# A change to a kernel

A Trainium2 kernel in raw Bass. Each change is traced through the code before it is run; then its result is given, and at the end why.

## The inputs

From the reference program:

~~~python
kernel_name = 'mk_decoder_postln_d1_seqx_r4_f1f54d'
~~~

The reference program's inputs, by name, type and shape:

~~~text
x: float32 [2, 512, 1024]
ctx_4096: float32 [2, 1024, 1024]
L0_attn_qkv_w: float32 [12288, 1024]
L0_attn_out_w: float32 [1024, 4096]
L0_attn_gate_w: float32 [4096, 1024]
L0_attn_norm_w: float32 [4096]
L0_xattn_x1_scale: float32 [1]
L0_xattn_x1_zp: float32 [1]
L0_xattn_x2_scale: float32 [1]
L0_xattn_x2_zp: float32 [1]
L0_ffn_up: float32 [16, 64, 256]
L0_ffn_down: float32 [16, 256, 64]
L0_ffn_perm: int32 [1024]
~~~

## The kernel

This version passes the check below. Parts that the changes do not touch are left out, as marked.

~~~python
import concourse.bass as bass
from concourse import mybir
from contextlib import ExitStack
F32 = mybir.dt.float32
F16 = mybir.dt.float16
BF16 = mybir.dt.bfloat16
I32 = mybir.dt.int32
ALU = mybir.AluOpType
ACT = mybir.ActivationFunctionType
P = 128
B, S, D = 2, 512, 1024
KT = D // P
ST = S // P
H, HD = 32, 128
GH = 2
NG = H // GH
HT = S // 2
CTX = 1024
FH, FD, FM = 16, 64, 256
FP = FH * FD // P
HALF = 512
W_SCALE = 64.0
G_SCALE = 1.0 / 16.0
EPS = 1e-5
Q_MAX = 255.0
Q_MID = 128.0
ROUND = 1.5 * 2.0 ** 23
LAYER_IDX, N_LAYERS = 1, 32
NSTAGE = 5
NH = 8
POOL_SUMS = (0, 2, 4)
QT = KT // 2
BLK = QT * P
PRODUCTS = {1: (0, 0, 0), 2: (1, 1, 0), 3: (6, 3, 1), 4: (3, 6, 2), 5: (2, 2, 1), 6: (4, 4, 1), 7: (5, 5, 2)}
UNITS = (0, 1, 2, 3)
LAST_UNITS = (0, 2, 1, 3)
AHEAD = 2
LAG = 3
BEHIND = 3
STAGGER = (1, 1)
SCORE_GROUPS = ((0,), (1, 3), (2,))
S_OFF = {0: 0, 1: S, 3: 2 * S - P, 2: 2 * S}
N_SCORES = sum(S - P * j for j in range(ST))
SEMAPHORES = (
    ["const_in", "ones_set", "quant_set", "x_hi", "x_lo", "w_hi", "w_lo", "sig", "silu", "qkv_hi", "qkv_lo",
     "gate_sig", "score_mm", "decayed", "s_hi", "s_lo", "attend_mm", "sq", "gated", "g_hi", "g_lo", "ssq", "out_mm",
     "acc", "ctx_scaled", "ctx_clamped", "row_mm", "row", "norm_mm", "norm_var", "norm_eps", "norm_rstd",
     "resid", "stats", "aggr", "var_eps", "rstd", "shift", "normed", "q1_scaled", "q1_clamped", "q1_n", "q1_tmm",
     "q1_t", "rsum_mm", "rsum", "rowed", "x_mm", "x_acc", "t_mm", "t_copy", "ffn_in", "up_mm", "gelu", "down_mm", "y", "sum_act", "sum1", "sq_pool", "sum2", "sq_last", "total_mm", "mean", "mean2", "var", "var_c",
     "inv", "rs", "y_sub", "y_pool", "y_mul", "stored", "bits_set", "x_t1", "x_t3", "x_t2", "x_t4", "pair_sum",
     "prod_mm", "seeded", "p7_copied", "u3", "c22", "v_mm", "v_copied", "v_sub"]
    + ["stashed", "stash_out"] + [f"ctx_in{b}" for b in range(B)] + [f"pair_in{i}" for i in range(2)] + [f"v_turned{r}" for r in range(GH * 2)] + [f"xm_in{i}" for i in range(4)]
    + [f"raw_in{i}" for i in range(NSTAGE)] + [f"raw_out{i}" for i in range(NSTAGE)]
    + [f"decay_in{i}" for i in range(2)]
    + [f"gathered{b}_{p}" for b in range(B) for p in range(FP)]
)
HELD = ("held", 0)
class Ring:
    def __init__(self, slots, free_at):
        self.slots, self.free_at, self.at = list(slots), free_at, 0
    def take(self):
        assert any(self.free_at[slot] is not HELD for slot in self.slots)
        while self.free_at[self.slots[self.at]] is HELD:
            self.at = (self.at + 1) % len(self.slots)
        slot, self.at = self.slots[self.at], (self.at + 1) % len(self.slots)
        token, self.free_at[slot] = self.free_at[slot], HELD
        return slot, slot, token
    def give(self, slot, token):
        self.free_at[slot] = token
    def join(self, other):
        self.slots += other.slots
class Plan:
    def __init__(self):
        self.steps, self.value = [], {}
        self.bank_free = [None] * 8
        self.ring, self.main_ring, self.aring = (Ring(r, self.bank_free) for r in (range(3), range(3, 7), range(7, 8)))
        self.raw = Ring(range(NSTAGE), [None] * NSTAGE)
# ... lines 78 to 100 left out
    def tick(self, name, by=1):
        self.value[name] = self.value.get(name, 0) + by
        return name, self.value[name]
    def add(self, kind, **fields):
        fields["kind"] = kind
        self.steps.append(fields)
        return fields
    def load(self, b, s):
        i, slot, free = self.raw.take()
        self.add("load", b=b, s=s, slot=slot, free=free)
        return i, self.tick(f"raw_in{slot}", 16)
    def load_ffn_weights(self, free):
        for name in ("up", "down"):
            self.add("ffn_load", name=name, free=free)
            self.ffn_w = self.tick("ffn_in", 16)
    def stash_scale(self):
        item = self.stash = self.unsplit.pop(0)
        self.add("stash_scale", slot=item["slot"], landed=item["landed"])
        item["scaled"] = self.tick("ctx_scaled")
    def stash_round(self):
        item = self.stash
        _, b, i = item["what"]
        clamped = self.tick("ctx_clamped")
        self.add("stash_round", b=b, i=i, slot=item["slot"], scaled=item["scaled"], clamped=clamped,
                 done=self.tick("stashed"))
        self.pair_slot_free[item["slot"]] = self.tick("stash_out", 16)
    def load_ctx(self, b, free):
        for i in range(2):
            self.add("ctx_load", b=b, i=i, free=free[i], stashed=("stash_out", self.value["stash_out"]))
            self.ctx_done[b] = self.tick(f"ctx_in{b}", 16)
    def load_pair(self, what):
        slot = self.loads % 2
        self.loads += 1
        self.add("pair_load", what=what, slot=slot, free=self.pair_slot_free[slot])
        landed = self.tick(f"pair_in{slot}", 16)
        self.unsplit.append(dict(what=what, slot=slot, landed=landed))
# ... lines 137 to 144 left out
        ready = (item["landed"], item["s1"], item["s4"])[part]
# ... lines 146 to 170 left out
        free = {1: self.bank_free[0], 7: self.bank_free[2], 2: self.t_seeded, 6: self.t_seeded, 5: self.t_u3,
                4: self.t_u3, 3: self.t_c22}[i]
# ... lines 173 to 180 left out
    def seed(self):
        self.add("seed", mm=self.t_mm[1], free=self.bank_free[1])
        self.t_seeded = self.tick("seeded")
    def copy_p7(self):
        self.add("copy_p7", mm=self.t_mm[7], free=self.s7_free)
        self.t_p7 = self.tick("p7_copied")
    def add_u3(self):
        self.add("u3", mm=self.t_mm[6], p7=self.t_p7)
        self.t_u3 = self.tick("u3")
    def add_c22(self):
        self.add("c22", mm=self.t_mm[5])
        self.t_c22 = self.tick("c22")
    def result(self, r):
        place, sign = ((0, 1.0), (1, 1.0), (2, -1.0), (None, -1.0))[r]
        return self.t_c22 if r == 3 else self.t_mm[(2, 3, 4)[r]], place, sign
    def release(self, place, token):
        if place is None:
            self.s7_free = token
        else:
            self.bank_free[place] = token
    def gate_out(self, r):
        done, place, sign = self.result(r)
        self.add("gate_out", r=r, done=done, place=place, sign=sign, free=self.gate_free[r // 2])
        self.gate_done[r // 2] = self.tick("gate_sig")
        self.release(place, self.gate_done[r // 2])
    def silu(self, done, place, sign, dst, dst_free):
        gi = self.sig_at % 2
        self.sig_at += 1
        st = self.add("silu", done=done, place=place, sign=sign, gi=gi, sig_free=self.sig_free[gi], sig=self.tick("sig"),
                      silu=self.tick("silu"), dst=dst, free=dst_free, hi=self.tick("qkv_hi"))
        self.sig_free[gi] = st["silu"]
        return self.tick("qkv_lo")
    def qk_out(self, which, r):
        done, place, sign = self.result(r)
        lo = self.silu(done, place, sign, (which, r), self.qk_free)
        self.release(place, lo)
        self.qk_done[(which, r // 2)] = lo
    def v_out(self, r):
        done, place, sign = self.result(r)
        lo = self.silu(done, place, sign, ("v_unit", r), self.s_free if r == 0 else self.vo_free)
        self.release(place, lo)
        self.add("v_turn", r=r, ready=lo, free=max(self.v_hl_free))
        self.v_turned[r] = self.tick(f"v_turned{r}", 16)
        if r == 0:
            self.s_free = self.v_turned[r]
        if r == 1:
            self.v_done = [[self.v_turned[2:], self.v_turned[:2]] for _ in range(B)]
    def begin_v(self, b):
        (_, bank0, free0), (_, bank1, free1) = self.main_ring.take(), self.main_ring.take()
        return dict(b=b, banks=(bank0, bank1), free=(free0, free1), mm=[None, None])
    def part_v(self, v, part):
        b, half, x = v["b"], part % 2, (0, 2, 1, 3)[part]
        met = x in self.x_block_met
        self.x_block_met.add(x)
        before = (v["free"][0], v["free"][1], v.get("copied"), v.get("sub"))[part]
# ... lines 236 to 246 left out
        else:
            v["mm"][half] = self.vo_free = mm
    def end_v(self, v, half):
        bank = v["banks"][half]
        done = self.silu(v["mm"][half], bank, 1.0, ("v", v["b"], half), self.v_hl_free[v["b"]])
        self.v_done[v["b"]] = [[done]] * GH
        self.main_ring.give(bank, done)
    def values(self, b):
        v = self.begin_v(b)
        self.part_v(v, 0)
        self.part_v(v, 1)
        self.part_v(v, 2)
        self.end_v(v, 0)
        self.part_v(v, 3)
        self.end_v(v, 1)
    def scores(self, n, unit):
        h, b = n * GH + unit // 2, unit % 2
        st = self.add("scores", h=h, b=b, qk=max(self.qk_done[("q", unit // 2)], self.qk_done[("k", unit // 2)]),
                      s_free=self.s_free, decay=self.decay_ready[h % 2], parts=[])
        for _ in SCORE_GROUPS:
# ... lines 267 to 274 left out
    def attend(self, n, unit):
        h, b = n * GH + unit // 2, unit % 2
        i, bank, free = self.aring.take()
        gi = self.sig_at % 2
        self.sig_at += 1
        st = self.add("attend", h=h, b=b, bank=bank, free=free, s=self.s_ready, v=self.v_done[b][h % GH], gi=gi,
                      mm=self.tick("attend_mm"), sq_free=self.sig_free[gi], sq=self.tick("sq"),
                      gate=self.gate_done[h % GH], gated=self.tick("gated"), g_free=self.g_free[b],
                      hi=self.tick("g_hi"), ssq_before=self.ssq_done)
# ... lines 284 to 288 left out
        self.ssq_done = self.sig_free[gi] = self.tick("ssq")
    def out(self, n, b, s, half):
        i, bank, free = self.main_ring.take()
        st = self.add("out", n=n, b=b, s=s, half=half, bank=bank, free=free, w=self.vo_ready[1] if n < NG - 1 else self.late_ready,
                      gated=max(self.g_done[(i, b)] for i in range(GH)), mm=self.tick("out_mm"),
                      before=self.acc_done.get((b, s, half)))
        self.acc_done[(b, s, half)] = self.tick("acc")
        self.main_ring.give(bank, self.acc_done[(b, s, half)])
        self.g_free[b] = st["mm"]
        if n < NG - 1:
            self.vo_free = st["mm"]
    def load_decay(self, h):
        slot = h % 2
        self.add("decay", h=h, free=self.decay_free[slot])
        self.decay_ready[slot] = self.tick(f"decay_in{slot}", 16)
    def x_split(self, block):
        self.add("x_split", block=block, hi=self.tick("x_hi"))
        self.x_block[block] = self.tick("x_lo")
    def context_row(self, b):
        st = self.add("context_row", b=b, ready=self.ctx_done[b], row_free=self.row_free, parts=[])
        for _ in range(2):
            i, bank, free = self.ring.take()
            part = dict(bank=bank, free=free, mm=self.tick("row_mm"))
            self.row_done[b] = self.tick("row")
            self.ring.give(i, self.row_done[b])
            st["parts"].append(part)
    def norm(self, s, b, ready):
        self.add("stats", b=b, s=s, ready=ready, stats=self.tick("stats"), aggr=self.tick("aggr"),
                 eps=self.tick("var_eps"), rstd=self.tick("rstd"))
        yield None
        st = self.add("normalise", b=b, s=s, rstd=("rstd", self.steps_rstd(b, s)), shift=self.tick("shift"))
        yield self.tick("normed")
    def steps_rstd(self, b, s):
        return next(st["rstd"][1] for st in reversed(self.steps) if st["kind"] == "stats" and (st["b"], st["s"]) == (b, s))
    def rows_tile(self, b, s):
        i, bank, free = self.ring.take()
        st = self.add("row_scale", b=b, s=s, bank=bank, free=free, ssq=self.ssq_done, mm=self.tick("norm_mm"),
                      var=self.tick("norm_var"))
        rs = self.tick("norm_rstd")
        self.ring.give(i, st["var"])
        j, landed = self.load(b, s)
        yield
        st = self.add("residual", b=b, s=s, slot=j, rs=rs, landed=landed, acc=self.acc_done[(b, s, 1)])
        done = self.tick("resid")
        self.raw.give(j, done)
        for x1 in self.norm(s, b, done):
            yield
        j, slot, free = self.raw.take()
        st = self.add("quantise", b=b, s=s, slot=slot, free=free, x=x1, scaled=self.tick("q1_scaled"),
                      clamped=self.tick("q1_clamped"), dst_free=self.q1n_free[(b, s % 2)])
        q1n = self.tick("q1_n")
        self.raw.give(j, q1n)
        yield
        i, bank, free = self.ring.take()
        st = self.add("q1_transpose", b=b, s=s, bank=bank, free=free, q1n=q1n, mm=self.tick("q1_tmm"),
                      dst_free=self.q1t_free[(b, s % 2)])
        self.q1n_free[(b, s % 2)] = st["mm"]
        q1t = self.tick("q1_t")
        self.ring.give(i, q1t)
        yield
        while self.row_done[b] is None:
            yield
        i, bank, free = self.ring.take()
        st = self.add("row_sum", b=b, s=s, bank=bank, free=free, q1t=q1t, ctx=self.ctx_done[b],
                      mm=self.tick("rsum_mm"), rsum=self.tick("rsum"), row=self.row_done[b])
        self.ring.give(i, st["rsum"])
        rowed = self.tick("rowed")
        st = self.add("ctx_product", b=b, s=s, rowed=rowed, parts=[])
        for _ in range(2):
            i, bank, free = self.ring.take()
            part = dict(bank=bank, free=free, mm=self.tick("x_mm"))
            done = self.tick("x_acc")
            self.ring.give(i, done)
            st["parts"].append(part)
        self.q1t_free[(b, s % 2)] = part["mm"]
        for x2 in self.norm(s, b, done):
            yield
        j, slot, free = self.raw.take()
        st = self.add("x2_store", b=b, s=s, slot=slot, free=free, x2=x2, parts=[])
        for _ in range(2):
            i, bank, bfree = self.ring.take()
            part = dict(bank=bank, free=bfree, mm=self.tick("t_mm"), copy=self.tick("t_copy"))
            self.ring.give(i, part["copy"])
            st["parts"].append(part)
        stored = self.tick(f"raw_out{slot}", 16)
        self.raw.give(j, stored)
        self.x2_stored[b].append(stored)
        self.x2_over[b] = part["mm"]
# ... lines 377 to 393 left out
        to_sum, to_total, totals, done = [], [], [], []
# ... lines 395 to 441 left out
        def total():
            if not to_total:
                return
            i, p, y, sq = to_total.pop(0)
            first, last = not totals, p == FP - 1
            if first:
                totals.extend(self.ring.take() for _ in range(2))
            self.add("total", b=b, p=p, i=i, y=y, sq=sq, first=first, last=last, banks=[t[1] for t in totals],
                     free=[t[2] for t in totals] if first else [None, None], sums=list(self.sum_free[b]))
            done[:] = self.tick("total_mm"), self.tick("total_mm")
            self.sq_last_free[i] = done[1]
# ... lines 453 to 464 left out
        st = self.add("last_stats", b=b, banks=[t[1] for t in totals], sum1=done[0], sum2=done[1],
                      mean=self.tick("mean"), mean2=self.tick("mean2"), var=self.tick("var"), var_c=self.tick("var_c"),
                      inv=self.tick("inv"))
# ... lines 468 to 491 left out
    def load_next():
        if items:
            plan.load_pair(items.pop())
    def split_pair(part):
        if plan.unsplit and plan.unsplit[0]["what"][0] in ("gate", "q", "k", "vt"):
            plan.split_pair(part)
            if part == 2:
                load_next()
    def split_vo():
        plan.split_vo(0)
        plan.split_vo(1)
        load_next()
    def stash():
        plan.stash_scale()
        plan.stash_round()
        load_next()
    def x_load(block):
        plan.add("x_load", block=block)
        plan.tick(f"xm_in{block}", 16)
    def x_sum(name):
        plan.add(name)
        plan.tick(name)
# ... lines 514 to 546 left out
    def product_pair(kind, n, slots, order=(1, 7, 2, 6, 5, 4, 3)):
        def out(r):
            if kind == "v":
                plan.v_out(r)
            elif kind != "gate":
                plan.qk_out(kind, r)
        def fill(place):
            for f in slots.get(place, ()):
                f()
        fill("start")
        met = set()
# ... lines 558 to 574 left out
        def score(i):
            return lambda: plan.scores(n - 1, UNITS[i])
        def attend(i):
            return lambda: plan.attend(n - 1, UNITS[i])
        def out(*js):
            return [lambda j=j: plan.out(n - 1, j // 8, j // 2 % 4, j % 2) for j in js]
        def part(i):
            return lambda: split_pair(i)
        def value(b):
            return lambda: plan.values(b)
        def gate(r):
            return lambda: plan.gate_out(r)
        def end_v(b, half):
            return lambda: plan.end_v(vs[b], half)
# ... lines 589 to 649 left out
def final_part(plan):
    n = NG - 1
    products_over = plan.t_mm[3]
    for slot in range(NSTAGE):
        plan.raw.free_at[slot] = plan.tmp_free if slot == 4 else plan.pair_slot_free[slot // 2]
    late = plan.unsplit[0]["slot"]
    def out(n, *js):
        for j in js:
            plan.out(n, j // 8, j // 2 % 4, j % 2)
    def run(*phases, until):
        done = set()
        while not until(done):
            for phase, steps in phases:
                for _ in range(steps):
                    if phase not in done and not until(done):
                        try:
                            next(phase)
                        except StopIteration:
                            done.add(phase)
    def some(phase, steps):
        for _ in range(steps):
            next(phase, None)
    plan.split_vo(0)
    plan.split_vo(1)
    for slot in (2 * late, 2 * late + 1):
        plan.raw.free_at[slot] = plan.pair_slot_free[late]
# ... lines 676 to 707 left out
    for _ in range(FP):
# ... lines 709 to 717 left out
def make_plan():
    plan = Plan()
    main_part(plan)
    final_part(plan)
    return plan
class Chip:
    def __init__(self, nc, stack, dram):
        def sb(name, shape, dt):
            return stack.enter_context(nc.sbuf_tensor(name, shape, dt))
        self.dram = dram
        self.sem = {n: stack.enter_context(nc.semaphore(n)) for n in SEMAPHORES}
        self.xb = sb("x_blocks", [P, 7, 2, QT, S], F16)
        self.acc = [sb(f"acc{b}", [P, ST, D], F32) for b in range(B)]
# ... lines 731 to 744 left out
        self.ident32 = sb("ident32", [P, P], F32)
        self.ident16 = sb("ident16", [P, P], BF16)
        self.ones32 = sb("ones32", [P, P], F32)
        self.ones16 = sb("ones16", [P, P], BF16)
        self.perm_sb = sb("perm_sb", [P, KT], I32)
        self.quant_sb = sb("quant_sb", [P, 4], F32)
        self.qc = sb("quant_consts", [P, 8], F32)
        self.neg_half = sb("neg_half", [P, ST], F32)
        self.stats = sb("stats", [P, B * ST, 2, 6], F32)
        self.small = sb("small", [P, B * ST, 8], F32)
        self.x2p = [a[:, :, :].rearrange("p t d -> p (t d)").rearrange("p (k s) -> p k s", k=KT) for a in self.acc]
        block = [self.xb[:, i].rearrange("p n k s -> p (n k s)") for i in range(7)]
        self.ctx_block = [[block[2 * b + i].bitcast(BF16) for i in range(2)] for b in range(B)]
        self.ctx_q = [[block[2 * b + k // 4].bitcast(BF16)[:, k % 4 * D:(k % 4 + 1) * D] for k in range(KT)]
                      for b in range(B)]
        ffn = self.wp[:, :, :, :, :].rearrange("p w n c m -> p (w n c m)").bitcast(F32)
        self.up_sb, self.down_sb = (ffn[:, i * 2 * D:(i + 1) * 2 * D] for i in range(2))
        self.vo_late = block[4].rearrange("p (n m) -> p n m", n=2)
        raw_flat = self.raw_pair[:, :, :, :].rearrange("p w c m -> p (w c m)")
        self.raw = [raw_flat[:, i * D:(i + 1) * D] for i in range(4)]
# ... lines 765 to 773 left out
        self.q1_n = [[self.gates[:, b, i].bitcast(BF16) for i in range(2)] for b in range(B)]
# ... lines 775 to 781 left out
        self.banks = [stack.enter_context(nc.psum_tensor(f"bank{i}", [P, HALF], F32)) for i in range(8)]
# ... lines 783 to 799 left out
    def pair_blocks(self, part, slot, wp):
        blocks = (slice(0, 2), slice(2, 4), slice(4, 7))[part]
        src = self.sums_pair[:, :] if part == 2 else self.raw_pair[:, slot, blocks]
        return src.rearrange("p c m -> p (c m)"), [self.wp[:, wp, n, blocks].rearrange("p c m -> p (c m)")
                                                    for n in range(2)]
    def stash_of(self, slot):
        raw = self.raw_pair[:, slot].rearrange("p c m -> p (c m)").rearrange("p (k d) -> p k d", k=2)
        return raw, raw.bitcast(BF16)[:, :, 0:D]
    def vo_part(self, part, slot, late):
        src = self.raw_pair[:, slot, 2 * part:2 * part + 2].rearrange("p c m -> p (c m)")
        dst = self.vo_late if late else self.vo
        return src, [dst[:, n, part * D:(part + 1) * D] for n in range(2)]
    def x_source(self, block):
        first, last = slice(0, QT), slice(QT, KT)
        return {0: (self.x2p[0][:, first, :], 1.0, "xm_in0", 16), 1: (self.x2p[0][:, last, :], 1.0, "xm_in3", 16),
                2: (self.t1_32, 1.0, "x_t1", 1), 3: (self.x2p[1][:, last, :], 1.0, "xm_in2", 16),
                4: (self.t2_32, -1.0, "x_t2", 1), 5: (self.x2p[1][:, first, :], 1.0, "x_t3", 1),
                6: (self.x2p[0][:, last, :], 1.0, "x_t4", 1)}[block]
    def placed(self, place):
        return self.s7[:, :] if place is None else self.banks[place][:, :]
    def split_target(self, dst):
        if dst[0] == "v":
            return [self.v_hl[:, dst[2], n, dst[1]].rearrange("p i g d -> p (i g d)") for n in range(2)]
        if dst[0] == "v_unit":
            return [self.v_units[dst[1]][:, n * S:(n + 1) * S] for n in range(2)]
        name, r = dst
        return [self.units[name][:, r // 2, n, :, r % 2 * HT:(r % 2 + 1) * HT] for n in range(2)]
    def gate_at(self, st):
        return self.gates[:, st["h"] % GH, st["b"]]
    def small_of(self, st):
        return self.small[:, st["b"] * ST + st["s"]]
    def stats_of(self, st):
        return self.stats[:, st["b"] * ST + st["s"]]
def like(ap, dst):
    return ap if len(dst.shape) == 2 else ap.rearrange("p (b s) -> p b s", b=B)
def until(engine, sem, token):
    if token is not None:
        engine.wait_ge(sem[token[0]], token[1])
def sync_program(sp, c, plan):
    sem = c.sem
    for st in plan.steps:
        kind = st["kind"]
        if kind == "load":
            until(sp, sem, st["free"])
            sp.dma_start(c.raw[st["slot"]][:, :], c.dram["x_n"][st["b"], st["s"]]).then_inc(sem[f"raw_in{st['slot']}"], 16)
        elif kind == "ffn_load":
            until(sp, sem, st["free"])
# ... lines 847 to 849 left out
            until(sp, sem, st["free"])
# ... lines 851 to 853 left out
            until(sp, sem, st["free"])
            sp.dma_start(c.raw_pair[:, slot].rearrange("p (h c) m -> p h (c m)", h=GH),
                         c.pair_source(st["what"])).then_inc(sem[f"pair_in{slot}"], 16)
        elif kind == "v_turn":
            r = st["r"]
            sp.wait_ge(sem["qkv_lo"], st["ready"][1])
            until(sp, sem, st["free"])
            sp.dma_start(c.v_hl[:, r % 2, :, :, :, 1 - r // 2].rearrange("p n b i d -> p (n b i) d"),
# ... lines 862 to 865 left out
                         c.stash_of(st["slot"])[1]).then_inc(sem["stash_out"], 16)
        elif kind == "ctx_load":
            b, i = st["b"], st["i"]
            until(sp, sem, st["free"])
# ... lines 870 to 877 left out
def three(pe, out, pairs):
    n = 3 * len(pairs)
    m = 0
    for (a_hi, a_lo), (b_hi, b_lo) in pairs:
        for a, b in ((a_hi, b_hi), (a_hi, b_lo), (a_lo, b_hi)):
            m += 1
            last = pe.matmul(out, a, b, start=m == 1, stop=m == n)
    return last
def tensor_program(pe, c, plan):
    sem = c.sem
    for st in plan.steps:
        kind = st["kind"]
# ... lines 890 to 898 left out
            until(pe, sem, st["free"])
# ... lines 900 to 912 left out
            until(pe, sem, st["before"])
# ... lines 914 to 929 left out
                until(pe, sem, part["free"])
# ... lines 931 to 938 left out
            until(pe, sem, st["free"])
# ... lines 940 to 953 left out
            until(pe, sem, st["free"])
# ... lines 955 to 962 left out
            pe.wait_ge(sem[f"ctx_in{b}"], st["ready"][1])
            for half, part in enumerate(st["parts"]):
                bank, outs = c.banks[part["bank"]], slice(half * HALF, (half + 1) * HALF)
                until(pe, sem, part["free"])
# ... lines 967 to 971 left out
            until(pe, sem, st["free"])
# ... lines 973 to 977 left out
            until(pe, sem, st["free"])
            pe.wait_ge(sem["quant_set"], 1)
            pe.wait_ge(sem["q1_n"], st["q1n"][1])
            for k in range(KT):
                mm = pe.transpose(ps[:, k * P:(k + 1) * P], src[:, k * P:(k + 1) * P], c.ident16[:, :])
            mm.then_inc(sem["q1_tmm"])
        elif kind == "row_sum":
            bank, qt = c.banks[st["bank"]], c.q1_t[b][st["s"] % 2]
            until(pe, sem, st["free"])
# ... lines 987 to 995 left out
                until(pe, sem, part["free"])
# ... lines 997 to 1001 left out
            pe.wait_ge(sem["normed"], st["x2"][1])
            for half, part in enumerate(st["parts"]):
                bank = c.banks[part["bank"]]
                until(pe, sem, part["free"])
# ... lines 1006 to 1014 left out
                until(pe, sem, st["free"][a])
# ... lines 1016 to 1019 left out
            until(pe, sem, st["free"])
# ... lines 1021 to 1025 left out
        elif kind == "total":
            y, sq, first = c.x2p[b][:, st["p"], :], c.decay_sb[st["i"]][:, :], st["first"]
            tot1, tot2 = (c.banks[i][:, :] for i in st["banks"])
            until(pe, sem, st["free"][0])
            until(pe, sem, st["free"][1])
# ... lines 1031 to 1035 left out
            pe.wait_ge(sem["y"], st["y"][1])
            pe.matmul(tot1, c.ones32[:, :], y, start=first and not st["last"], stop=st["last"]).then_inc(sem["total_mm"])
            pe.wait_ge(sem["sq_last"], st["sq"][1])
            pe.matmul(tot2, c.ones32[:, :], sq, start=first and not st["last"], stop=st["last"]).then_inc(sem["total_mm"])
def scalar_program(act, c, plan):
    sem, d = c.sem, c.dram
# ... lines 1042 to 1044 left out
    for st in plan.steps:
        kind = st["kind"]
        b = st.get("b")
        if kind == "pair_split":
            src, (hi, _) = c.pair_blocks(st["part"], st["slot"], st["wp"])
            until(act, sem, st["free"])
            act.wait_ge(sem[st["ready"][0]], st["ready"][1])
            act.activation(hi, src, ACT.Copy, scale=W_SCALE).then_inc(sem["w_hi"])
        elif kind == "vo_split":
            src, (hi, _) = c.vo_part(st["part"], st["slot"], st["late"])
            for token in st["free"]:
                until(act, sem, token)
            act.wait_ge(sem[st["ready"][0]], st["ready"][1])
            act.activation(hi, src, ACT.Copy, scale=W_SCALE).then_inc(sem["w_hi"])
        elif kind == "x_split":
            src, sign, name, value = c.x_source(st["block"])
            src = src.rearrange("p k s -> p (k s)") if len(src.shape) == 3 else src
            act.wait_ge(sem[name], value)
            act.activation(c.xb[:, st["block"], 0].rearrange("p k s -> p (k s)"), src, ACT.Copy,
                           scale=sign).then_inc(sem["x_hi"])
        elif kind == "seed":
            act.wait_ge(sem["prod_mm"], st["mm"][1])
            until(act, sem, st["free"])
            act.activation(c.banks[1][:, :], c.banks[0][:, :], ACT.Copy).then_inc(sem["seeded"])
        elif kind == "copy_p7":
            act.wait_ge(sem["prod_mm"], st["mm"][1])
            until(act, sem, st["free"])
            act.activation(c.s7[:, :], c.banks[2][:, :], ACT.Copy).then_inc(sem["p7_copied"])
        elif kind == "gate_out":
            r = st["r"]
            act.wait_ge(sem[st["done"][0]], st["done"][1])
            until(act, sem, st["free"])
            dst = c.gates[:, r // 2, :, r % 2 * HT:(r % 2 + 1) * HT]
            act.activation(dst, like(c.placed(st["place"]), dst), ACT.Sigmoid,
                           scale=st["sign"] / W_SCALE).then_inc(sem["gate_sig"])
        elif kind == "v_copy":
            act.wait_ge(sem["v_mm"], st["mm"][1])
            until(act, sem, st["free"])
            act.activation(c.sig32[st["gi"]][:, :], c.banks[st["bank"]][:, :], ACT.Copy).then_inc(sem["v_copied"])
        elif kind == "silu":
            src, dst = c.placed(st["place"]), c.split_target(st["dst"])[0]
            act.wait_ge(sem[st["done"][0]], st["done"][1])
            until(act, sem, st["sig_free"])
            act.activation(c.sig32[st["gi"]][:, :], src, ACT.Sigmoid, scale=st["sign"] / W_SCALE).then_inc(sem["sig"])
            act.wait_ge(sem["silu"], st["silu"][1])
            until(act, sem, st["free"])
            act.activation(dst, like(src, dst), ACT.Copy).then_inc(sem["qkv_hi"])
        elif kind == "scores":
            for group, part in zip(SCORE_GROUPS, st["parts"]):
# ... lines 1094 to 1096 left out
                act.activation(c.s_hl[:, 0, at:at + width], c.banks[part["bank"]][:, 0:width], ACT.Copy,
                               scale=1.0).then_inc(sem["s_hi"])
        elif kind == "attend":
            bank = c.banks[st["bank"]]
            act.wait_ge(sem["attend_mm"], st["mm"][1])
            until(act, sem, st["sq_free"])
            act.activation(c.sig32[st["gi"]][:, :], bank[:, :], ACT.Square).then_inc(sem["sq"])
            act.wait_ge(sem["gated"], st["gated"][1])
            until(act, sem, st["g_free"])
            act.activation(c.g_hl[b][:, st["h"] % GH, 0], bank[:, :], ACT.Copy, scale=G_SCALE).then_inc(sem["g_hi"])
        elif kind == "stash_scale":
            src, _ = c.stash_of(st["slot"])
            act.wait_ge(sem[f"pair_in{st['slot']}"], st["landed"][1])
            act.wait_ge(sem["quant_set"], 1)
            act.activation(src, src, ACT.Relu, bias=c.z2, scale=c.inv2).then_inc(sem["ctx_scaled"])
        elif kind == "normalise":
            x, sm = c.acc[b][:, st["s"], :], c.small_of(st)
            act.wait_ge(sem["shift"], st["shift"][1])
            act.activation(x, x, ACT.Identity, bias=sm[:, 7:8], scale=sm[:, 3:4]).then_inc(sem["normed"])
        elif kind == "quantise":
            act.wait_ge(sem["normed"], st["x"][1])
            act.wait_ge(sem["quant_set"], 1)
            until(act, sem, st["free"])
            act.activation(c.raw[st["slot"]][:, :], c.acc[b][:, st["s"], :], ACT.Identity, bias=c.z1,
                           scale=c.inv1).then_inc(sem["q1_scaled"])
        elif kind == "q1_transpose":
            act.wait_ge(sem["q1_tmm"], st["mm"][1])
            until(act, sem, st["dst_free"])
            act.activation(c.q1_t[b][st["s"] % 2][:, :, :].rearrange("p k s -> p (k s)"),
                           c.banks[st["bank"]][:, :].bitcast(BF16), ACT.Copy).then_inc(sem["q1_t"])
        elif kind == "x2_store":
            raw = c.raw[st["slot"]]
            for half, part in enumerate(st["parts"]):
                act.wait_ge(sem["t_mm"], part["mm"][1])
                until(act, sem, st["free"])
                act.activation(raw[:, half * HALF:(half + 1) * HALF], c.banks[part["bank"]][:, :],
                               ACT.Copy).then_inc(sem["t_copy"])
            act.wait_ge(sem["t_copy"], part["copy"][1])
            cols = slice(st["s"] * P, (st["s"] + 1) * P)
            act.dma_start(d["scratch"][b].rearrange("(k p) s -> p k s", p=P)[:, :, cols],
                          raw[:, :].rearrange("p (k s) -> p k s", k=KT)).then_inc(sem[f"raw_out{st['slot']}"], 16)
        elif kind == "up":
            for a in range(2):
# ... lines 1140 to 1142 left out
        elif kind == "sums_first":
            act.wait_ge(sem["y"], st["y"][1])
            until(act, sem, st["free2"])
            act.activation(c.sums[b][1], c.x2p[b][:, st["p"], :], ACT.Square).then_inc(sem["sum_act"])
        elif kind == "square":
            act.wait_ge(sem["y"], st["y"][1])
            until(act, sem, st["free"])
            act.activation(c.decay_sb[st["i"]][:, :], c.x2p[b][:, st["p"], :], ACT.Square).then_inc(sem["sq_last"])
        elif kind == "last_stats":
            mean, rstd = c.sums[b][0], c.sums[b][1]
            act.wait_ge(sem["total_mm"], st["sum1"][1])
            act.activation(mean, c.banks[st["banks"][0]][:, :], ACT.Copy, scale=1.0 / D).then_inc(sem["mean"])
            act.wait_ge(sem["mean"], st["mean"][1])
            act.activation(rstd, mean, ACT.Square).then_inc(sem["mean2"])
            act.wait_ge(sem["inv"], st["inv"][1])
            act.activation(rstd, rstd, ACT.Sqrt).then_inc(sem["rs"])
def vector_program(dve, c, plan):
    sem = c.sem
# ... lines 1161 to 1163 left out
    dve.memset(c.ssq[:, :, :], 0.0).then_inc(sem["ones_set"])
    def split_low(src, scale, hi, lo):
        return dve.scalar_tensor_tensor(out=lo, in0=src, scalar=scale, in1=hi, op0=ALU.mult, op1=ALU.subtract)
    for st in plan.steps:
        kind = st["kind"]
# ... lines 1169 to 1216 left out
        elif kind == "silu":
            src, (hi, lo) = c.placed(st["place"]), c.split_target(st["dst"])
            dve.wait_ge(sem["sig"], st["sig"][1])
            dve.scalar_tensor_tensor(out=src, in0=src, scalar=st["sign"] / W_SCALE, in1=c.sig32[st["gi"]][:, :],
                                     op0=ALU.mult, op1=ALU.mult).then_inc(sem["silu"])
            dve.wait_ge(sem["qkv_hi"], st["hi"][1])
            split_low(like(src, lo), 1.0, hi, lo).then_inc(sem["qkv_lo"])
        elif kind == "out":
            bank, dst = c.banks[st["bank"]], c.acc[b][:, st["s"], st["half"] * HALF:(st["half"] + 1) * HALF]
            dve.wait_ge(sem["out_mm"], st["mm"][1])
            if st["n"] == 0:
                dve.tensor_copy(dst, bank[:, :]).then_inc(sem["acc"])
            else:
                dve.wait_ge(sem["acc"], st["before"][1])
                dve.tensor_tensor(dst, dst, bank[:, :], ALU.add).then_inc(sem["acc"])
        elif kind == "stash_round":
            src, dst = c.stash_of(st["slot"])
# ... lines 1234 to 1237 left out
        elif kind == "quant_consts":
# ... lines 1239 to 1243 left out
            dve.tensor_scalar(c.c2, c.z2, -1.0, Q_MID, ALU.mult, ALU.add)
            dve.tensor_tensor(c.s12, c.s1, c.s2, ALU.mult).then_inc(sem["norm_eps"])
            dve.wait_ge(sem["norm_eps"], 1)
            dve.tensor_tensor(c.c1s, c.c1, c.s12, ALU.mult)
            dve.tensor_tensor(c.c2s, c.c2, c.s12, ALU.mult).then_inc(sem["norm_eps"])
            dve.wait_ge(sem["norm_eps"], 2)
            dve.tensor_tensor(c.kc, c.c1s, c.c2, ALU.mult).then_inc(sem["norm_eps"])
            dve.wait_ge(sem["norm_eps"], 3)
            dve.tensor_scalar(c.kc, c.kc, float(CTX), None, ALU.mult).then_inc(sem["quant_set"])
            dve.wait_ge(sem["quant_set"], 1)
        elif kind == "scores":
# ... lines 1255 to 1272 left out
        elif kind == "attend":
# ... lines 1274 to 1278 left out
            dve.scalar_tensor_tensor(out=bank[:, :], in0=bank[:, :], scalar=c.nw_sb[:, h:h + 1],
                                     in1=c.gate_at(st), op0=ALU.mult, op1=ALU.mult).then_inc(sem["gated"])
            hi, lo = (c.g_hl[b][:, h % GH, i] for i in range(2))
            dve.wait_ge(sem["g_hi"], st["hi"][1])
            split_low(bank[:, :], G_SCALE, hi, lo).then_inc(sem["g_lo"])
        elif kind == "context_row":
            for half, part in enumerate(st["parts"]):
                dve.wait_ge(sem["row_mm"], part["mm"][1])
                until(dve, sem, st["row_free"])
                dve.tensor_scalar(c.ctx_row[b][:, half * HALF:(half + 1) * HALF], c.banks[part["bank"]][:, :], c.c1s, c.kc,
                                  ALU.mult, ALU.add).then_inc(sem["row"])
        elif kind == "row_scale":
            power = (G_SCALE * W_SCALE) ** 2
            dve.wait_ge(sem["norm_mm"], st["mm"][1])
            dve.tensor_scalar(c.small_of(st)[:, 4:5], c.banks[st["bank"]][:, 0:1], power / (H * HD), power * EPS,
                              ALU.mult, ALU.add).then_inc(sem["norm_var"])
        elif kind == "residual":
            x = c.acc[b][:, st["s"], :]
            dve.wait_ge(sem["norm_rstd"], st["rs"][1])
            dve.wait_ge(sem[f"raw_in{st['slot']}"], st["landed"][1])
            dve.wait_ge(sem["acc"], st["acc"][1])
            dve.scalar_tensor_tensor(out=x, in0=x, scalar=c.small_of(st)[:, 5:6], in1=c.raw[st["slot"]][:, :],
                                     op0=ALU.mult, op1=ALU.add).then_inc(sem["resid"])
        elif kind == "stats":
            x, sm, stats = c.acc[b][:, st["s"], :], c.small_of(st), c.stats_of(st)
            dve.wait_ge(sem[st["ready"][0]], st["ready"][1])
            dve.bn_stats(out=stats[:, 0, :], in_=x[:, 0:HALF])
            dve.bn_stats(out=stats[:, 1, :], in_=x[:, HALF:D]).then_inc(sem["stats"])
            dve.wait_ge(sem["stats"], st["stats"][1])
            dve.bn_aggr(out=sm[:, 0:2], in_=stats[:, :, :]).then_inc(sem["aggr"])
        elif kind == "normalise":
            sm = c.small_of(st)
            dve.wait_ge(sem["rstd"], st["rstd"][1])
            dve.tensor_scalar(sm[:, 7:8], sm[:, 0:1], sm[:, 3:4], -1.0, ALU.mult, ALU.mult).then_inc(sem["shift"])
        elif kind == "quantise":
            src = c.raw[st["slot"]][:, :]
            dve.wait_ge(sem["q1_scaled"], st["scaled"][1])
            dve.tensor_scalar(src, src, 0.0, Q_MAX, ALU.max, ALU.min).then_inc(sem["q1_clamped"])
            dve.wait_ge(sem["q1_clamped"], st["clamped"][1])
            until(dve, sem, st["dst_free"])
            dve.tensor_scalar(c.q1_n[b][st["s"] % 2][:, :], src, ROUND, ROUND + Q_MID, ALU.add,
                              ALU.subtract).then_inc(sem["q1_n"])
        elif kind == "row_sum":
            x, sm = c.acc[b][:, st["s"], :], c.small_of(st)
            dve.wait_ge(sem["rsum_mm"], st["mm"][1])
            dve.tensor_scalar(sm[:, 6:7], c.banks[st["bank"]][:, 0:1], c.c2s, None, ALU.mult).then_inc(sem["rsum"])
            dve.wait_ge(sem["rsum"], st["rsum"][1])
            dve.wait_ge(sem["row"], st["row"][1])
            dve.scalar_tensor_tensor(out=x, in0=x, scalar=sm[:, 6:7], in1=c.ctx_row[b][:, :], op0=ALU.add,
                                     op1=ALU.add).then_inc(sem["rowed"])
        elif kind == "ctx_product":
            for half, part in enumerate(st["parts"]):
                x = c.acc[b][:, st["s"], half * HALF:(half + 1) * HALF]
                dve.wait_ge(sem["x_mm"], part["mm"][1])
                dve.wait_ge(sem["rowed"], st["rowed"][1])
                dve.scalar_tensor_tensor(out=x, in0=c.banks[part["bank"]][:, :], scalar=c.s12, in1=x, op0=ALU.mult,
                                         op1=ALU.add).then_inc(sem["x_acc"])
        elif kind == "down":
            if st["mc"] == 1:
                y = c.x2p[b][:, st["p"], :]
                dve.wait_ge(sem["down_mm"], st["mm"][1])
                dve.tensor_tensor(y, c.banks[st["bank"]][:, :], y, ALU.add).then_inc(sem["y"])
        elif kind == "last_stats":
            var, rstd = c.banks[st["banks"][1]][:, :], c.sums[b][1]
            dve.wait_ge(sem["mean2"], st["mean2"][1])
            dve.wait_ge(sem["total_mm"], st["sum2"][1])
            dve.scalar_tensor_tensor(out=var, in0=var, scalar=1.0 / D, in1=rstd, op0=ALU.mult,
                                     op1=ALU.subtract).then_inc(sem["var"])
            dve.wait_ge(sem["var"], st["var"][1])
            dve.tensor_scalar(var, var, 0.0, EPS, ALU.max, ALU.add).then_inc(sem["var_c"])
            dve.wait_ge(sem["var_c"], st["var_c"][1])
            dve.reciprocal(rstd, var).then_inc(sem["inv"])
        elif kind == "last_shift":
            if b == 1:
# ... lines 1353 to 1355 left out
        elif kind == "last_scale":
            y = c.x2p[b][:, st["p"], :]
            dve.wait_ge(sem[st["y"][0]], st["y"][1])
            dve.wait_ge(sem["rs"], st["rs"][1])
            dve.tensor_tensor(y, y, c.sums[b][1], ALU.mult).then_inc(sem["y_mul"])
def gpsimd_program(pool, c, plan):
    sem, d = c.sem, c.dram
    for st in plan.steps:
        kind = st["kind"]
# ... lines 1365 to 1368 left out
            until(pool, sem, st["free"])
# ... lines 1370 to 1375 left out
            pool.tensor_tensor(s4, a12, s2, ALU.add).then_inc(sem["pair_sum"])
        elif kind == "attend":
            pool.wait_ge(sem["sq"], st["sq"][1])
            pool.wait_ge(sem[st["ssq_before"][0]], st["ssq_before"][1])
            pool.tensor_tensor(c.ssq[:, b], c.ssq[:, b], c.sig32[st["gi"]][:, :], ALU.add).then_inc(sem["ssq"])
        elif kind == "row_scale":
            sm = c.small_of(st)
            pool.wait_ge(sem["norm_var"], st["var"][1])
            pool.tensor_tensor(sm[:, 5:6], sm[:, 4:5], c.neg_half[:, 0:1], ALU.pow).then_inc(sem["norm_rstd"])
        elif kind == "stats":
            sm = c.small_of(st)
            pool.wait_ge(sem["aggr"], st["aggr"][1])
            pool.tensor_scalar(sm[:, 2:3], sm[:, 1:2], EPS, None, ALU.add).then_inc(sem["var_eps"])
            pool.wait_ge(sem["var_eps"], st["eps"][1])
            pool.tensor_tensor(sm[:, 3:4], sm[:, 2:3], c.neg_half[:, 0:1], ALU.pow).then_inc(sem["rstd"])
        elif kind == "gather":
            p = st["p"]
            for token in st["stored"]:
                pool.wait_ge(sem[token[0]], token[1])
# ... lines 1395 to 1403 left out
        elif kind == "sums":
            y, (sum1, sum2) = c.x2p[b][:, st["p"], :], c.sums[b]
            pool.wait_ge(sem["y"], st["y"][1])
            until(pool, sem, st["sq_free"])
            pool.tensor_tensor(c.sq32[:, :], y, y, ALU.mult).then_inc(sem["sq_pool"])
            until(pool, sem, st["free1"])
            pool.tensor_tensor(sum1, sum1, y, ALU.add).then_inc(sem["sum1"])
# ... lines 1411 to 1424 left out
def decoder_program(nc, dram):
    plan = make_plan()
    with ExitStack() as stack:
        c = Chip(nc, stack, dram)
        sync_program(nc.sync, c, plan)
        tensor_program(nc.tensor, c, plan)
        scalar_program(nc.scalar, c, plan)
        vector_program(nc.vector, c, plan)
        gpsimd_program(nc.gpsimd, c, plan)
def kernel(x, ctx_4096, L0_attn_qkv_w, L0_attn_out_w, L0_attn_gate_w, L0_attn_norm_w, L0_xattn_x1_scale,
# ... lines 1435 to 1438 left out
    def rows(a):
        return np.ascontiguousarray(a)
# ... lines 1441 to 1465 left out
    dram = {n: nc.dram_tensor(n, a.shape, mybir.dt.from_np(a.dtype), kind="ExternalInput").ap() for n, a in data.items()}
    dram["out"] = [nc.dram_tensor(f"out_t{b}", (D, S), F32, kind="ExternalOutput").ap() for b in range(B)]
    dram["ctx16"] = [nc.dram_tensor(f"ctx16_{b}", (P, KT * D), BF16, kind="Internal").ap() for b in range(B)]
    dram["scratch"] = [nc.dram_tensor(f"x2_t{b}", (D, S), F32, kind="Internal").ap() for b in range(B)]
# ... lines 1470 to 1473 left out
~~~

## The check

Each version is built for the chip and then run in the instruction-level simulator with its race detector on. The run must end, and the outputs must be finite and agree with the reference within bounds. A version can fail by a data race, a semaphore race, a deadlock, NaN or inf, wrong values, a read of memory that it has not written, or a refusal by the build. The simulator fills memory that was never written with NaN and refuses most reads of bytes that still belong to an earlier tile.

## Change 1, to the kernel above

~~~diff
--- before.py
+++ after.py
@@ -38,6 +38,7 @@
 LAG = 3
 BEHIND = 3
 STAGGER = (1, 1)
+SUMMED = ((1, 2), ())
 SCORE_GROUPS = ((0,), (1, 3), (2,))
 S_OFF = {0: 0, 1: S, 3: 2 * S - P, 2: 2 * S}
 N_SCORES = sum(S - P * j for j in range(ST))
@@ -45,7 +46,7 @@
     ["const_in", "ones_set", "quant_set", "x_hi", "x_lo", "w_hi", "w_lo", "sig", "silu", "qkv_hi", "qkv_lo",
      "gate_sig", "score_mm", "decayed", "s_hi", "s_lo", "attend_mm", "sq", "gated", "g_hi", "g_lo", "ssq", "out_mm",
      "acc", "ctx_scaled", "ctx_clamped", "row_mm", "row", "norm_mm", "norm_var", "norm_eps", "norm_rstd",
-     "resid", "stats", "aggr", "var_eps", "rstd", "shift", "normed", "q1_scaled", "q1_clamped", "q1_n", "q1_tmm",
+     "resid", "stats", "aggr", "neg_mean", "sq_sum", "var_eps", "rstd", "shift", "shift_pool", "normed", "q1_scaled", "q1_clamped", "q1_n", "q1_tmm",
      "q1_t", "rsum_mm", "rsum", "rowed", "x_mm", "x_acc", "t_mm", "t_copy", "ffn_in", "up_mm", "gelu", "down_mm", "y", "sum_act", "sum1", "sq_pool", "sum2", "sq_last", "total_mm", "mean", "mean2", "var", "var_c",
      "inv", "rs", "y_sub", "y_pool", "y_mul", "stored", "bits_set", "x_t1", "x_t3", "x_t2", "x_t4", "pair_sum",
      "prod_mm", "seeded", "p7_copied", "u3", "c22", "v_mm", "v_copied", "v_sub"]
@@ -312,14 +313,21 @@
             self.row_done[b] = self.tick("row")
             self.ring.give(i, self.row_done[b])
             st["parts"].append(part)
-    def norm(self, s, b, ready):
-        self.add("stats", b=b, s=s, ready=ready, stats=self.tick("stats"), aggr=self.tick("aggr"),
-                 eps=self.tick("var_eps"), rstd=self.tick("rstd"))
+    def norm(self, s, b, ready, which, slot, free):
+        if which in SUMMED[b]:
+            means = [self.tick("neg_mean") for _ in range(which)]
+            st = self.add("squares", b=b, s=s, ready=ready, which=which, means=means, slot=slot, free=free,
+                          sum=self.tick("sq_sum"), eps=self.tick("var_eps"), rstd=self.tick("rstd"))
+            shift = self.tick("shift_pool")
+        else:
+            st = self.add("stats", b=b, s=s, ready=ready, stats=self.tick("stats"), aggr=self.tick("aggr"),
+                          eps=self.tick("var_eps"), rstd=self.tick("rstd"))
+            shift = None
+        if which == 1:
+            self.raw.give(slot, st.get("sum", ready))
         yield None
-        st = self.add("normalise", b=b, s=s, rstd=("rstd", self.steps_rstd(b, s)), shift=self.tick("shift"))
+        st = self.add("normalise", b=b, s=s, rstd=st["rstd"], shift=shift or self.tick("shift"), own=shift is None)
         yield self.tick("normed")
-    def steps_rstd(self, b, s):
-        return next(st["rstd"][1] for st in reversed(self.steps) if st["kind"] == "stats" and (st["b"], st["s"]) == (b, s))
     def rows_tile(self, b, s):
         i, bank, free = self.ring.take()
         st = self.add("row_scale", b=b, s=s, bank=bank, free=free, ssq=self.ssq_done, mm=self.tick("norm_mm"),
@@ -330,8 +338,7 @@
         yield
         st = self.add("residual", b=b, s=s, slot=j, rs=rs, landed=landed, acc=self.acc_done[(b, s, 1)])
         done = self.tick("resid")
-        self.raw.give(j, done)
-        for x1 in self.norm(s, b, done):
+        for x1 in self.norm(s, b, done, 1, j, None):
             yield
         j, slot, free = self.raw.take()
         st = self.add("quantise", b=b, s=s, slot=slot, free=free, x=x1, scaled=self.tick("q1_scaled"),
@@ -361,9 +368,9 @@
             self.ring.give(i, done)
             st["parts"].append(part)
         self.q1t_free[(b, s % 2)] = part["mm"]
-        for x2 in self.norm(s, b, done):
+        j, slot, free = self.raw.take()
+        for x2 in self.norm(s, b, done, 2, slot, free):
             yield
-        j, slot, free = self.raw.take()
         st = self.add("x2_store", b=b, s=s, slot=slot, free=free, x2=x2, parts=[])
         for _ in range(2):
             i, bank, bfree = self.ring.take()
@@ -751,7 +758,7 @@
         self.qc = sb("quant_consts", [P, 8], F32)
         self.neg_half = sb("neg_half", [P, ST], F32)
         self.stats = sb("stats", [P, B * ST, 2, 6], F32)
-        self.small = sb("small", [P, B * ST, 8], F32)
+        self.small = sb("small", [P, B * ST, 10], F32)
         self.x2p = [a[:, :, :].rearrange("p t d -> p (t d)").rearrange("p (k s) -> p k s", k=KT) for a in self.acc]
         block = [self.xb[:, i].rearrange("p n k s -> p (n k s)") for i in range(7)]
         self.ctx_block = [[block[2 * b + i].bitcast(BF16) for i in range(2)] for b in range(B)]
@@ -1109,9 +1116,22 @@
             act.wait_ge(sem[f"pair_in{st['slot']}"], st["landed"][1])
             act.wait_ge(sem["quant_set"], 1)
             act.activation(src, src, ACT.Relu, bias=c.z2, scale=c.inv2).then_inc(sem["ctx_scaled"])
+        elif kind == "squares":
+            x, sm, raw = c.acc[b][:, st["s"], :], c.small_of(st), c.raw[st["slot"]]
+            act.wait_ge(sem[st["ready"][0]], st["ready"][1])
+            if st["which"] == 1:
+                act.activation(sm[:, 8:9], sm[:, 0:1], ACT.Copy, scale=-1.0 / D).then_inc(sem["neg_mean"])
+            else:
+                act.activation(sm[:, 8:9], sm[:, 0:1], ACT.Identity, bias=sm[:, 1:2], scale=1.0).then_inc(sem["neg_mean"])
+                act.wait_ge(sem["neg_mean"], st["means"][0][1])
+                act.activation(sm[:, 8:9], sm[:, 8:9], ACT.Copy, scale=-1.0 / D).then_inc(sem["neg_mean"])
+            act.wait_ge(sem["neg_mean"], st["means"][-1][1])
+            until(act, sem, st["free"])
+            act.activation(raw[:, :], x, ACT.Square, bias=sm[:, 8:9], scale=1.0,
+                           accum_out=sm[:, 9:10]).then_inc(sem["sq_sum"])
         elif kind == "normalise":
             x, sm = c.acc[b][:, st["s"], :], c.small_of(st)
-            act.wait_ge(sem["shift"], st["shift"][1])
+            until(act, sem, st["shift"])
             act.activation(x, x, ACT.Identity, bias=sm[:, 7:8], scale=sm[:, 3:4]).then_inc(sem["normed"])
         elif kind == "quantise":
             act.wait_ge(sem["normed"], st["x"][1])
@@ -1298,7 +1318,8 @@
             dve.wait_ge(sem[f"raw_in{st['slot']}"], st["landed"][1])
             dve.wait_ge(sem["acc"], st["acc"][1])
             dve.scalar_tensor_tensor(out=x, in0=x, scalar=c.small_of(st)[:, 5:6], in1=c.raw[st["slot"]][:, :],
-                                     op0=ALU.mult, op1=ALU.add).then_inc(sem["resid"])
+                                     op0=ALU.mult, op1=ALU.add,
+                                     accum_out=c.small_of(st)[:, 0:1] if 1 in SUMMED[b] else None).then_inc(sem["resid"])
         elif kind == "stats":
             x, sm, stats = c.acc[b][:, st["s"], :], c.small_of(st), c.stats_of(st)
             dve.wait_ge(sem[st["ready"][0]], st["ready"][1])
@@ -1308,8 +1329,9 @@
             dve.bn_aggr(out=sm[:, 0:2], in_=stats[:, :, :]).then_inc(sem["aggr"])
         elif kind == "normalise":
             sm = c.small_of(st)
-            dve.wait_ge(sem["rstd"], st["rstd"][1])
-            dve.tensor_scalar(sm[:, 7:8], sm[:, 0:1], sm[:, 3:4], -1.0, ALU.mult, ALU.mult).then_inc(sem["shift"])
+            if st["own"]:
+                dve.wait_ge(sem["rstd"], st["rstd"][1])
+                dve.tensor_scalar(sm[:, 7:8], sm[:, 0:1], sm[:, 3:4], -1.0, ALU.mult, ALU.mult).then_inc(sem["shift"])
         elif kind == "quantise":
             src = c.raw[st["slot"]][:, :]
             dve.wait_ge(sem["q1_scaled"], st["scaled"][1])
@@ -1332,7 +1354,8 @@
                 dve.wait_ge(sem["x_mm"], part["mm"][1])
                 dve.wait_ge(sem["rowed"], st["rowed"][1])
                 dve.scalar_tensor_tensor(out=x, in0=c.banks[part["bank"]][:, :], scalar=c.s12, in1=x, op0=ALU.mult,
-                                         op1=ALU.add).then_inc(sem["x_acc"])
+                                         op1=ALU.add, accum_out=c.small_of(st)[:, half:half + 1]
+                                         if 2 in SUMMED[b] else None).then_inc(sem["x_acc"])
         elif kind == "down":
             if st["mc"] == 1:
                 y = c.x2p[b][:, st["p"], :]
@@ -1382,6 +1405,14 @@
             sm = c.small_of(st)
             pool.wait_ge(sem["norm_var"], st["var"][1])
             pool.tensor_tensor(sm[:, 5:6], sm[:, 4:5], c.neg_half[:, 0:1], ALU.pow).then_inc(sem["norm_rstd"])
+        elif kind == "squares":
+            sm = c.small_of(st)
+            pool.wait_ge(sem["sq_sum"], st["sum"][1])
+            pool.tensor_scalar(sm[:, 2:3], sm[:, 9:10], 1.0 / D, EPS, ALU.mult, ALU.add).then_inc(sem["var_eps"])
+            pool.wait_ge(sem["var_eps"], st["eps"][1])
+            pool.tensor_tensor(sm[:, 3:4], sm[:, 2:3], c.neg_half[:, 0:1], ALU.pow).then_inc(sem["rstd"])
+            pool.wait_ge(sem["rstd"], st["rstd"][1])
+            pool.tensor_tensor(sm[:, 7:8], sm[:, 8:9], sm[:, 3:4], ALU.mult).then_inc(sem["shift_pool"])
         elif kind == "stats":
             sm = c.small_of(st)
             pool.wait_ge(sem["aggr"], st["aggr"][1])
~~~

### Trace

1. The hunks in order.
 - A `SUMMED = ((1, 2), ())` constant: batch 0 uses a new path for both norms, batch 1 for neither.
 - `SEMAPHORES` gains `neg_mean`, `sq_sum`, `shift_pool`.
 - `Plan.norm` takes `which, slot, free`, emits either `squares` or `stats`, gives the raw slot back for `which == 1`, and passes `own` to `normalise`; `steps_rstd` goes.
 - `rows_tile`: the `raw.give` after `residual` moves into `norm`, and the `raw.take` for `x2_store` moves ahead of the second norm.
 - `small` grows from 8 to 10 columns.
 - ScalarE: a `squares` branch writes `sm[8:9]`, `sm[9:10]` and a raw slot. `normalise` waits on whichever token `shift` holds.
 - VectorE: `residual` and `ctx_product` gain `accum_out` into `sm[0:1]` and `sm[half:half+1]` for batch 0; `normalise` computes only if `own`.
 - GpSimd: a `squares` branch writes `sm[2:3]`, `sm[3:4]`, `sm[7:8]`.

2. Resources. The listed semaphores number 86 up to `v_sub`, then 2 stash, 2 `ctx_in`, 2 `pair_in`, 4 `v_turned`, 4 `xm_in`, 10 raw, 2 decay and 2*8 gathered, so 128. Three more make 131, below the 256 that the Trainium skill gives per core. `small` grows by 8 rows * 2 * 4 = 64 bytes a partition; the total cannot be formed because part of `Chip.__init__` is left out.

3. Token values. For batch 0, first norm: `means = [("neg_mean", 1)]`, `sum = ("sq_sum", 1)`, then `var_eps`, `rstd`, `shift_pool`. For a second norm `means` has two values, and the ScalarE branch increments `neg_mean` twice there and once otherwise, so counts match. `var_eps` and `rstd` are ticked by both `squares` and `stats`, in the order the steps are added, and GpSimd alone increments them in that same step order. `shift` is ticked only when `shift or self.tick("shift")` sees None, which is exactly when `own` is true and VectorE increments. A nonempty tuple is truthy, so no stray tick is made. Does removal of `steps_rstd` change the wait? The old value was `("rstd", n)` from the same step; `st["rstd"]` is that tuple. VectorE uses `st["rstd"][1]`, so it is unchanged.

4. First norm, batch 0, tile 0. VectorE `residual` writes x and `accum_out` to `sm[0:1]`, then increments `resid`. ScalarE waits on `st["ready"]` = that `resid`, forms `sm[8:9] = -sum/D`, waits `neg_mean`, and runs Square with bias `sm[8:9]` into `c.raw[slot]`. Is the raw slot still being read by VectorE? The only reader, `in1=c.raw[st["slot"]]`, completed before `resid`. The DMA into it was waited on by that same VectorE instruction through `raw_in`. `free` is None there, which `until` skips. The sum of squares about the mean lands in `sm[9:10]`; GpSimd computes `/D + EPS`, then the power, then `sm[8:9]*sm[3:4]` = -mean*rstd. That is the old shift value, so the arithmetic agrees.

5. GpSimd ordering. The skill warns that consecutive Pool instructions do not order the cores and that a semaphore wait is required. The branch has `pool.wait_ge(sem["var_eps"], ...)` before the power and `pool.wait_ge(sem["rstd"], ...)` before the product. `sm[8:9]` is covered too: ScalarE waited `neg_mean` before Square, and Pool waits `sq_sum`. Closed.

6. `normalise` for batch 0 writes x in place on ScalarE after `shift_pool`. Square's read of x ended before `sq_sum`, which Pool waited on, so the write-after-read holds. `sm[3:4]` was written before `shift_pool` with a Pool wait between. VectorE no longer waits on `rstd`; does a later VectorE access lose cover? Its next touch of this x is `row_sum`, which waits `rsum_mm`; the chain runs `normed`, `quantise`, `q1_n`, `q1_tmm`, `q1_t`, row matmul. The TensorE wait lines for `row_sum` are partly left out, but they are unchanged.

7. Second norm. `ctx_product` half 0 writes `sm[0:1]`, half 1 writes `sm[1:2]`, after `x_mm` and `rowed`. The earlier reader of `sm[0:1]` is ScalarE's Copy, followed by Square, `normed` and the chain of step 6, and VectorE waits `rowed`, its own increment after `rsum_mm`. ScalarE waits the last `x_acc`, which counts both halves. It adds the two with `bias=sm[:, 1:2]`, increments and waits `neg_mean`, and scales in place. Overwriting `sm[8:9]` follows Pool's earlier read, since ScalarE waited `shift_pool` in the first `normalise`; the same covers `sm[9:10]`. Pool's second write of `sm[7:8]` follows the first `normalise` read through `normed`, `x_acc`, `sq_sum`. Closed.

8. Raw slot in the second norm. Square writes `c.raw[slot]` only after `until(act, sem, st["free"])`. The old tokens are `raw_out`, `q1_n`, `sq_sum` or `resid`, all from earlier steps. `x2_store` overwrites the slot after `t_mm`, which follows `normed`, which follows Square. The store DMA later reads after `t_copy`. For batch 1 the slot is taken early but untouched until `x2_store`, which still has the `free` wait.

9. Reload after a first norm. `raw.give(slot, st.get("sum", ready))` gives `sq_sum` for batch 0, `resid` for batch 1. The `load` step waits that token before its DMA. Through `sq_sum` the next `raw_in` increment is also ordered after VectorE's wait on the last one. No semaphore race is seen.

10. Can the longer hold exhaust the 5 slots and trip `assert any(... is not HELD ...)`? The slot from `load` is held over one yield, as before. The x2 slot is now held over the norm's two yields; earlier it was taken and given inside one resume. `quantise` takes and gives in one resume. With tiles of one batch a step apart, at most about two x2 slots are held per batch, so four over two batches. Tiles bunched at `while self.row_done[b] is None` could raise that. `rows_phase` and part of `final_part` are left out, so the interleaving cannot be counted.

11. Deadlock at run time. Every new wait names a token ticked in an earlier step, or in the same step by an instruction whose own waits are earlier: ScalarE `sq_sum`, then Pool, then the later `normalise`. No cycle is formed.

12. Operand legality. `accum_out` destinations are `[P, 1]` FP32 in SBUF. The skill describes accumulator outputs for both ScalarE and VectorE, though it does not name `scalar_tensor_tensor` among them. In its new branch GpSimd touches only `small` and `neg_half`, never PSUM. Copy, Identity and Square already appear in this program. If the accumulator is the plain sum of outputs, each half's sum is fresh and the mean is correct; op1 is add in both.

13. Weighing. The riskiest new access is Square's write into a raw slot still shared with loads and stores; the waits on `resid` or `st["free"]`, and the `sq_sum` token given back, close it. What remains open is slot exhaustion in the unseen interleaving and builder support for `accum_out` on `scalar_tensor_tensor`. Neither is shown to fail by a printed line, so the forecast is a pass.

Verdict before the run: it passes the check (chance of passing: 76 in 100).

### Result

The version passed the check. It also gave the right result on a Trainium2 chip.

## Why change 1 passed

A near version failed with a semaphore race:

~~~text
SemaphoreRace: DVE (I-19756) increments semaphore 139:shift from 5 to 6 and is not ordered after Activation (I-15718)'s wait for it >= 4, which can be met by Pool (I-20764) (incremented it to 4) and also by this update: on hardware the wait may pass after either.
~~~

From that version to this one:

~~~diff
--- before.py
+++ after.py
@@ -47,5 +47,5 @@
      "gate_sig", "score_mm", "decayed", "s_hi", "s_lo", "attend_mm", "sq", "gated", "g_hi", "g_lo", "ssq", "out_mm",
      "acc", "ctx_scaled", "ctx_clamped", "row_mm", "row", "norm_mm", "norm_var", "norm_eps", "norm_rstd",
-     "resid", "stats", "aggr", "neg_mean", "sq_sum", "var_eps", "rstd", "shift", "normed", "q1_scaled", "q1_clamped", "q1_n", "q1_tmm",
+     "resid", "stats", "aggr", "neg_mean", "sq_sum", "var_eps", "rstd", "shift", "shift_pool", "normed", "q1_scaled", "q1_clamped", "q1_n", "q1_tmm",
      "q1_t", "rsum_mm", "rsum", "rowed", "x_mm", "x_acc", "t_mm", "t_copy", "ffn_in", "up_mm", "gelu", "down_mm", "y", "sum_act", "sum1", "sq_pool", "sum2", "sq_last", "total_mm", "mean", "mean2", "var", "var_c",
      "inv", "rs", "y_sub", "y_pool", "y_mul", "stored", "bits_set", "x_t1", "x_t3", "x_t2", "x_t4", "pair_sum",
@@ -319,5 +319,5 @@
             st = self.add("squares", b=b, s=s, ready=ready, which=which, means=means, slot=slot, free=free,
                           sum=self.tick("sq_sum"), eps=self.tick("var_eps"), rstd=self.tick("rstd"))
-            shift = self.tick("shift")
+            shift = self.tick("shift_pool")
         else:
             st = self.add("stats", b=b, s=s, ready=ready, stats=self.tick("stats"), aggr=self.tick("aggr"),
@@ -1132,5 +1132,5 @@
         elif kind == "normalise":
             x, sm = c.acc[b][:, st["s"], :], c.small_of(st)
-            act.wait_ge(sem["shift"], st["shift"][1])
+            until(act, sem, st["shift"])
             act.activation(x, x, ACT.Identity, bias=sm[:, 7:8], scale=sm[:, 3:4]).then_inc(sem["normed"])
         elif kind == "quantise":
@@ -1413,5 +1413,5 @@
             pool.tensor_tensor(sm[:, 3:4], sm[:, 2:3], c.neg_half[:, 0:1], ALU.pow).then_inc(sem["rstd"])
             pool.wait_ge(sem["rstd"], st["rstd"][1])
-            pool.tensor_tensor(sm[:, 7:8], sm[:, 8:9], sm[:, 3:4], ALU.mult).then_inc(sem["shift"])
+            pool.tensor_tensor(sm[:, 7:8], sm[:, 8:9], sm[:, 3:4], ALU.mult).then_inc(sem["shift_pool"])
         elif kind == "stats":
             sm = c.small_of(st)
~~~

The weakest place is the shift that `normalise` on ScalarE waits for. After the change two engines produce it. GpSimd computes `sm[:, 7:8]` for batch 0 in the `squares` branch, and VectorE computes it for batch 1 when `st["own"]` holds. The plan numbers ticks in step order, but neither engine waits for the other's shift, so that order does not bind them.

The near version had both engines increment `shift`. Its message names the pair. Activation (I-15718) waits for `shift` >= 4, which Pool (I-20764) was meant to supply. DVE (I-19756), which raises it from 5 to 6, is not ordered after that wait and can also meet it. ScalarE could then read a `sm[:, 7:8]` that Pool has not written.

In the passing version `shift = self.tick("shift_pool")` and `.then_inc(sem["shift_pool"])` give Pool its own count, and `until(act, sem, st["shift"])` waits on whichever name the token holds. `shift` is incremented by VectorE only and `shift_pool` by Pool only, each in its own step order. The rule behind the message: an increment that a wait does not count, and that can also meet it in place of one it counts, must be ordered after that wait or after the increments that the wait counts. Before the change VectorE was the only incrementer of `shift`.

The trace in hindsight. The deciding step is 3, and only in part. It establishes that `shift` is ticked exactly when VectorE increments and that `shift_pool` belongs to the other path. It never says that one name shared by the two engines would race, and the last step ranks the raw slot as riskiest instead.

Step 8 is incomplete in "The old tokens are `raw_out`, `q1_n`, `sq_sum` or `resid`": `final_part` first sets every slot's token to `plan.tmp_free` or `plan.pair_slot_free[slot // 2]`. Whether a second norm takes a slot that still holds one of those depends on lines left out; the wait on `st["free"]` covers it either way.

Step 10's figure of about two slots per batch was a guess over lines that are left out, part of `final_part` among them; the result settles that the slots sufficed. It also settles step 12's doubt about `accum_out` on `scalar_tensor_tensor`.

To carry over. When a change moves part of the work that increments a semaphore to a second engine, check whether waits on that name can be met by either engine's increments. If they can and nothing orders the two engines, plan order does not, and giving each its own name, as `shift_pool` has here, is one cure.
